# Expert pipeline: order of PSUM evacuation and gating on ScalarE, and semaphore waits of the split gate/up products on TensorE

A Trainium2 kernel in raw Bass, reviewed for correctness before it was run.

## The reference

~~~python
import numpy as np
import jax
import jax.numpy as jnp
def _softmax(x, axis=-1):
    return jax.nn.softmax(x, axis=axis)
def _gelu(x):
    return jax.nn.gelu(x, approximate=True)
def _silu(x):
    return jax.nn.silu(x)
def _sigmoid(x):
    return jax.nn.sigmoid(x)
def _layernorm(x, axis=-1, eps=1e-05):
    m = jnp.mean(x, axis=axis, keepdims=True)
    v = jnp.var(x, axis=axis, keepdims=True)
    return (x - m) / jnp.sqrt(v + eps)
def _scatter_add(tgt, idx, src, axis=0):
    return tgt.at[idx].add(src)
def _segment_sum(src, seg, n):
    return jax.ops.segment_sum(src, seg, n)
kernel_name = 'mk_prb_d1_jaxref_r8_e9d5bd'
def setup_inputs(seed: int=0):
    np.random.seed(seed)
    _w = jnp.asarray
    def _L0_attn_setup():
        import jax, jax.numpy as jnp
        import numpy as np
        EMB, KDIM, B, S = (128, 64, 8, 256)
        key = jax.random.key(seed)
        kx, kq, kk, kv1, kv2 = jax.random.split(key, 5)
        def xavier(k, shape):
            fan_in, fan_out = shape
            lim = (6.0 / (fan_in + fan_out)) ** 0.5
            return jax.random.uniform(k, shape, jnp.float32, -lim, lim)
        return {'x': jax.random.normal(kx, (B, S, EMB), jnp.float32), 'w_q': xavier(kq, (EMB, KDIM)), 'w_k': xavier(kk, (EMB, KDIM)), 'w_v1': xavier(kv1, (EMB, KDIM)), 'w_v2': xavier(kv2, (KDIM, EMB))}
    _L0_attn_in = _L0_attn_setup()
    def _L0_ffn_setup():
        import jax, jax.numpy as jnp
        import numpy as np
        E = 16
        H = 128
        F = 256
        TOP_K = 1
        B, S = (2, 128)
        key = jax.random.key(seed)
        ks = jax.random.split(key, 7)
        s = 0.02
        return {'hidden_states': jax.random.normal(ks[0], (B, S, H), jnp.float32), 'w_router': jax.random.normal(ks[1], (E, H), jnp.float32) * s, 'gate_up_proj': jax.random.normal(ks[2], (E, H, 2 * F), jnp.float32) * s, 'down_proj': jax.random.normal(ks[3], (E, F, H), jnp.float32) * s, 'w_gate': jax.random.normal(ks[4], (F, H), jnp.float32) * s, 'w_up': jax.random.normal(ks[5], (F, H), jnp.float32) * s, 'w_down': jax.random.normal(ks[6], (H, F), jnp.float32) * s}
    _L0_ffn_in = _L0_ffn_setup()
    _d = {'L0_attn_x': _L0_attn_in['x'], 'L0_attn_w_q': _L0_attn_in['w_q'], 'L0_attn_w_k': _L0_attn_in['w_k'], 'L0_attn_w_v1': _L0_attn_in['w_v1'], 'L0_attn_w_v2': _L0_attn_in['w_v2'], 'L0_ffn_w_router': _L0_ffn_in['w_router'], 'L0_ffn_gate_up_proj': _L0_ffn_in['gate_up_proj'], 'L0_ffn_down_proj': _L0_ffn_in['down_proj'], 'L0_ffn_w_gate': _L0_ffn_in['w_gate'], 'L0_ffn_w_up': _L0_ffn_in['w_up'], 'L0_ffn_w_down': _L0_ffn_in['w_down']}
    _x0 = _d['L0_attn_x']
    _d['L0_attn_x'] = jax.random.normal(jax.random.fold_in(jax.random.key(seed), 1), (4, 1024, 128), dtype=_x0.dtype)
    del _x0
    return _d
def reference(L0_attn_x, L0_attn_w_q, L0_attn_w_k, L0_attn_w_v1, L0_attn_w_v2, L0_ffn_w_router, L0_ffn_gate_up_proj, L0_ffn_down_proj, L0_ffn_w_gate, L0_ffn_w_up, L0_ffn_w_down):
    def _L0_attn_ref(x, w_q, w_k, w_v1, w_v2):
        import jax, jax.numpy as jnp
        import numpy as np
        EMB, KDIM, B, S = (128, 64, 8, 256)
        seq = x.shape[1]
        queries = jnp.einsum('bse,ek->bsk', x, w_q)
        keys = jnp.einsum('bse,ek->bsk', x, w_k)
        scale = w_q.shape[1] ** (-0.5)
        scores = jnp.einsum('bqk,bsk->bqs', queries, keys) * scale
        causal = jnp.tril(jnp.ones((seq, seq), dtype=bool))
        scores = jnp.where(causal[None, :, :], scores, -jnp.inf)
        attn = jax.nn.softmax(scores, axis=-1)
        values = jnp.einsum('bsk,ke->bse', jnp.einsum('bse,ek->bsk', x, w_v1), w_v2)
        return jnp.einsum('bqs,bse->bqe', attn, values)
    def _L0_ffn_ref(hidden_states, w_router, gate_up_proj, down_proj, w_gate, w_up, w_down):
        import jax, jax.numpy as jnp
        import numpy as np
        E = 16
        H = 128
        F = 256
        TOP_K = 1
        B, S = (2, 128)
        b, s, h = hidden_states.shape
        x = hidden_states.reshape(-1, h)
        logits = x @ w_router.T
        _, top_idx = jax.lax.top_k(logits, TOP_K)
        mask = jax.nn.one_hot(top_idx, E, dtype=logits.dtype).sum(axis=1)
        scores = jax.nn.sigmoid(logits) * mask
        masked_inputs = scores.T[:, :, None] * x[None, :, :]
        gate_up = jnp.einsum('eth,ehf->etf', masked_inputs, gate_up_proj)
        gate, up = jnp.split(gate_up, 2, axis=-1)
        expert_out = jnp.einsum('etf,efh->eth', up * jax.nn.silu(gate), down_proj)
        shared = jax.nn.silu(x @ w_gate.T) * (x @ w_up.T) @ w_down.T
        out = shared + expert_out.sum(axis=0)
        return out.reshape(b, s, h)
    x = L0_attn_x
    xn = _layernorm(x, axis=-1)
    x = x + _L0_attn_ref(xn, L0_attn_w_q, L0_attn_w_k, L0_attn_w_v1, L0_attn_w_v2) + _L0_ffn_ref(xn, L0_ffn_w_router, L0_ffn_gate_up_proj, L0_ffn_down_proj, L0_ffn_w_gate, L0_ffn_w_up, L0_ffn_w_down)
    return x
_drawn_inputs = setup_inputs
def setup_inputs(seed=0):
    import zlib
    import numpy as np
    out = dict(_drawn_inputs(seed))
    spreads = {}
    factors = {'L0_ffn_w_router': 8.0,
     'L0_ffn_gate_up_proj': 8.0,
     'L0_ffn_down_proj': 8.0,
     'L0_ffn_w_gate': 6.961,
     'L0_ffn_w_up': 6.905,
     'L0_ffn_w_down': 6.879}
    for name, (base, spread) in spreads.items():
        noise = np.random.default_rng([zlib.crc32(name.encode()), seed]).standard_normal(out[name].shape)
        drawn = base * np.exp(spread * noise) if base else spread * noise
        out[name] = jnp.asarray(drawn.astype(out[name].dtype))
    for name, factor in factors.items():
        out[name] = (out[name] * factor).astype(out[name].dtype)
    return out
~~~

## The kernel before

This version passed the check below.

Parts that the change does not touch are left out, as marked.

~~~python
from contextlib import ExitStack
import numpy as np
import concourse.bass as bass
import concourse.mybir as mybir
from concourse.alu_op_type import AluOpType as ALU
ACT = mybir.ActivationFunctionType
AX = mybir.AxisListType
F32 = mybir.dt.float32
F32R = mybir.dt.float32r
BF16 = mybir.dt.bfloat16
I32 = mybir.dt.int32
U32 = mybir.dt.uint32
U16 = mybir.dt.uint16
P = 128
GT = 4
GC = GT * P
EPS = 1e-5
MASKED = -3.0e38
NO_TOKEN = 1 << 20
def build(nc, x, w_small, w_gate_up, w_down, scratch, y_rows, out):
    B, S, EMB = x.shape
    NT = B * S // P
    NG = NT // GT
    BT = S // P
    BG = BT // GT
    NE, FE = w_down.shape[1], w_down.shape[2]
    KD = 64
    FC = FE // P
    NS = scratch.shape[0] // P
    NP = NS // 2
    ID, SCORE, ROW = P, P + 1, P + 2
    VR = KD + NE
    EB = NE // B
# ... lines 34 to 40 left out
    WS = DOWN0 + FC * P
    assert w_small.shape[1] == WS
    STEPS = GT + 2 * GT
    with ExitStack() as ctx:
# ... lines 45 to 66 left out
        vr_all = sb("vr_all", [P, NT, VR])
        weh = sb("weh", [P, NE, 2 * FE], F32R)
        we_raw = nc.alloc_sbuf_tensor_at("we_raw", [P, NE, 2 * FE], F32, offset=top[0])
        wel = sb("wel", [P, NE, 2 * FE], F32R)
        wed = sb("wed", [P, NE, FE])
        identf = sb("identf", [P, P])
# ... lines 73 to 122 left out
        (rt_over,), b_end = overlay(c_end, [("rt_over", [1, NS, NE], F32)])
        d, d_end = overlay(rows_start, [(f"xeh{q}", [P, 2, P], F32R) for q in range(2)]
                           + [(f"xel{q}", [P, 2, P], F32R) for q in range(2)]
                           + [(f"esg{q}", [P, 2, FE], F32) for q in range(2)]
                           + [(f"eh{q}", [P, 2, FE], F32) for q in range(2)]
                           + [(f"eht{q}", [P, 2, FC, P], F32) for q in range(2)])
        xeh, xel, esg, eh, eht = [d[2 * n:2 * n + 2] for n in range(5)]
        y, y_end = overlay(c_end, [(f"y{q}", [P, 2, P], F32) for q in range(NY)])
        h_last, last_end = overlay(max(a_end, b_end, y_end), [(f"h_last{c}", [P, GC], F32) for c in range(FC)])
        assert d_end <= rows_end
        assert max(a_end, b_end, y_end, last_end) <= nc.sbuf_usable_end, (a_end, b_end, y_end, nc.sbuf_usable_end)
        def psum(name, cols):
            return ctx.enter_context(nc.psum_tensor(name, [P, cols], F32))
        big = [psum(f"big{n}", 2 * GC) for n in range(2)]
        mid = [psum(f"mid{n}", GC) for n in range(2)]
        acc = [psum(f"acc{n}", GC) for n in range(2)]
        right = big[1][:, GC:2 * GC]
        def sem(name, n=None):
            if n is None:
                return ctx.enter_context(nc.semaphore(name))
            return [ctx.enter_context(nc.semaphore(f"{name}{i}")) for i in range(n)]
# ... lines 144 to 173 left out
        xe_loaded, info_loaded = sem("xe_loaded", 2), sem("info_loaded", NS // INFO)
        xet_done, xeh_ready, xel_ready = sem("xet_done"), sem("xeh_ready"), sem("xel_ready")
        egu_done, esg_ready, eh_ready = sem("egu_done"), sem("esg_ready"), sem("eh_ready")
        eht_done, eht_ready = sem("eht_done"), sem("eht_ready")
        ey_done, y_ready, y_sent = sem("ey_done"), sem("y_ready"), sem("y_sent", NY)
# ... lines 179 to 185 left out
        def score_block(i):
            at = (i % 2) * GC if i < GT else 0
            return big[i // 2 if i < GT else i % 2], at
        def weighed(b, g, r):
            if b == B - 1 and g == 1:
                return acc[1][:, 0:P] if r == GT - 1 else big[r // 2][:, r % 2 * GC:r % 2 * GC + P]
            return acc[g][:, r * P:(r + 1) * P]
        def flat(ap):
            return ap.rearrange("p a b -> p (a b)")
        def spread(ap, n):
# ... lines 196 to 200 left out
        SENT = [sum(used_tiles for used_tiles in ([2] * (NP - 1) + [1])[r::NY]) for r in range(NY)]
        def rows_at(p):
            return big[0] if isinstance(p, int) and p == 0 else mid[0]
        def used(p):
            return 1 if isinstance(p, int) and p == NP - 1 else 2
        @block.sync
        def _(sp):
# ... lines 208 to 226 left out
            def load_raw(col):
                for half in range(2):
                    at_half = slice(half * KD, (half + 1) * KD)
                    sp.dma_start(q_raw[at_half, :], qk_all[0:KD, bass.ds(col, S)]).then_inc(raw_ready, 16)
                    sp.dma_start(k_raw[at_half, :], qk_all[KD:P, bass.ds(col, S)]
                                 ).then_inc(raw_ready, 16)
            def store(t):
                sp.dma_start(out_tiles[:, bass.ds(t, GT), :], res[:, bass.ds(t, GT), :]).then_inc(out_written, 16)
            for u in range(2):
                sp.wait_ge(qk_kept[u], FIRST + 1)
# ... lines 237 to 253 left out
            def load_rows(first_slot, q):
                sp.dma_start(xe[q][:, :, :],
                             scratch[bass.ds(first_slot, 2 * P), :].rearrange("(v p) r -> p v r", p=P)
                             ).then_inc(xe_loaded[q], 16)
            def load_info(n):
# ... lines 259 to 299 left out
        def _(pool):
# ... lines 301 to 339 left out
            pool.iota(lastf[:, :], pattern=[[-1, NE]], base=NE, channel_multiplier=0,
                      allow_small_or_imprecise_dtypes=True).then_inc(const_made, 1)
            pool.iota(slot_first[:, :], pattern=[[P, NS]], base=0, channel_multiplier=0,
                      allow_small_or_imprecise_dtypes=True).then_inc(const_made, 1)
            pool.iota(rows[:, :, ID].bitcast(I32).rearrange("p (g j) -> p g j", j=GT),
                      pattern=[[GC, NG], [1, GT]], base=0, channel_multiplier=GT).then_inc(const_made, 1)
            def weights_lo(t):
                pool.wait_ge(weh_ready, ON_DVE + ((t + 1) * LOW_PIECE - 1) // (2 * FE) + 1)
                cols = slice(t * LOW_PIECE, (t + 1) * LOW_PIECE)
                experts = slice(ON_DVE, NE)
                pool.tensor_tensor(flat(wel[:, experts, :])[:, cols], flat(we_raw[:, experts, :])[:, cols],
                                   flat(weh[:, experts, :])[:, cols].bitcast(F32), ALU.subtract
                                   ).then_inc(wel_ready, 1)
            def normalize(g):
# ... lines 354 to 356 left out
                for t in range(GT):
                    pool.tensor_scalar(flat(rows[:, bass.ds(t0 + t, 1), 0:P]), flat(res[:, bass.ds(t0 + t, 1), :]),
                                      mean[:, u * GT + t:u * GT + t + 1], rstd[:, u * GT + t:u * GT + t + 1],
                                      ALU.subtract, ALU.mult).then_inc(xn_ready[u], 1)
# ... lines 361 to 368 left out
            for t in range(NT):
                if t >= FLY:
                    pool.wait_ge(row_sent[t % FLY], 16 * (t // FLY))
                pool.indirect_dma_start(scratch, bass.IndirectOffsetOnAxis(ap=slot[:, t:t + 1], axis=0),
                                        rows[:, t, :], None).then_inc(row_sent[t % FLY], 16)
                if t % 2 and t // 2 < PIECES - BEHIND:
# ... lines 375 to 391 left out
            for p in range(NP):
# ... lines 393 to 395 left out
                for t in range(2 * p, 2 * p + used(p)):
# ... lines 397 to 399 left out
                    elif p:
                        if k_column(p - 1) < S:
                            last_keys_hi(k_column(p - 1) + K_PIECE // 2, k_column(p))
                        if 1 < p and k_column(p - 2) < S:
                            last_keys_lo(k_column(p - 2), k_column(p - 1), 2 * p - 1)
                    pool.indirect_dma_start(y_rows, bass.IndirectOffsetOnAxis(ap=slot_info[:, t, 0:1].bitcast(U32), axis=0),
                                            y[p % NY][:, t % 2, :], None, bounds_check=NT * P - 1,
                                            oob_is_err=False).then_inc(y_sent[p % NY], 16)
            for g in range(ON_POOL):
                t = slice(g * GT, (g + 1) * GT)
                pool.wait_ge(att_added[g % BG], FIRST + g // BG + 1)
                pool.wait_ge(y_back[g], 16)
                pool.tensor_tensor(flat(res[:, t, :]), flat(res[:, t, :]), flat(expert_out[:, t, :]), ALU.add
                                   ).then_inc(y_summed, 1)
        @block.vector
        def _(dve):
# ... lines 416 to 420 left out
            def statistics(b, tiles):
                if not (isinstance(b, int) and b == 0):
                    dve.wait_ge(rstd_ready, 2 * b)
                for t in tiles:
                    dve.bn_stats(stats[:, t, :], flat(res[:, bass.ds(b * BT + t, 1), :])
                                 ).then_inc(ln_step, 1)
            def statistics_2(b, u=None):
# ... lines 428 to 448 left out
            def normalize(g):
# ... lines 450 to 452 left out
                for t in range(GT):
                    dve.tensor_scalar(flat(rows[:, bass.ds(t0 + t, 1), 0:P]), flat(res[:, bass.ds(t0 + t, 1), :]),
                                      mean[:, u * GT + t:u * GT + t + 1], rstd[:, u * GT + t:u * GT + t + 1],
                                      ALU.subtract, ALU.mult).then_inc(xn_ready[u], 1)
# ... lines 457 to 461 left out
            def hidden(g, c):
                dve.wait_ge(sg_ready[c], g + 1)
                if g < NG - 1:
                    dve.wait_ge(ffn_done, FIRST + g)
                dve.tensor_tensor((h if g < NG - 1 else h_last)[c][:, :], sg[c][:, :], big[c][:, GC:2 * GC], ALU.mult).then_inc(h_ready[c], 1)
            def add_shared(g):
                b, u = g // 2, g % 2
                dve.wait_ge(ffn_done, FIRST + g + 1)
                r = flat(res[:, bass.ds(g * GT, GT), :])
                dve.tensor_tensor(r, acc[u][:, :], r, ALU.add).then_inc(shared_added[u], 1)
            def top_logit(g):
                b, u = g // 2, g % 2
                dve.wait_ge(vr_kept[u], FIRST + b + 1)
                dve.tensor_reduce(highest[:, bass.ds(g * GT, GT)], vr_all[:, bass.ds(g * GT, GT), KD:VR], AX.X,
                                  ALU.max).then_inc(top_ready, 1)
            def to_score(g):
                b, u = g // 2, g % 2
                t = bass.ds((2 * b + u) * GT, GT)
                dve.wait_ge(tanh_ready, 2 * b + u + 1)
                dve.tensor_scalar(rows[:, t, SCORE], score[:, t], 0.5, 0.5, ALU.mult, ALU.add).then_inc(score_ready, 1)
            def choose(b, part):
                t = bass.ds(b * BT, BT)
                eq, sel, first = hot_eq[:, :, :], hot_sel[:, :, :], hot_first[:, :]
                if part == 0:
# ... lines 486 to 491 left out
                if part == 2:
                    dve.wait_ge(hot_step, 3 * b + 2)
                    dve.tensor_reduce(first, sel, AX.X, ALU.max).then_inc(hot_step, 1)
                if part == 3:
                    dve.wait_ge(hot_step, 3 * b + 3)
# ... lines 497 to 564 left out
            def weights_lo(e):
                dve.wait_ge(weh_ready, e + 1)
                dve.tensor_tensor(flat(wel[:, e:e + 1, :]), flat(we_raw[:, e:e + 1, :]),
                                  flat(weh[:, e:e + 1, :]).bitcast(F32), ALU.subtract).then_inc(wel_ready, 1)
            def split_q_lo(b, half):
                cols = slice(half * S // 2, (half + 1) * S // 2)
# ... lines 571 to 587 left out
            def sum_tiles(part):
                dve.wait_ge(onehot_ready, B)
                e = slice(part * NE // 2, (part + 1) * NE // 2)
                dve.tensor_tensor_scan(flat(upto_tile[:, e, :]), flat(same_expert[:, e, :]), flat(onehot[:, e, :]),
                                       0.0, ALU.mult, ALU.add).then_inc(tiles_summed, 1)
            padded, ends, rounded = (rt_small[:, n, :] for n in range(3))
# ... lines 594 to 603 left out
            def place_tokens():
                dve.wait_ge(ranked, 1)
                dve.tensor_reduce(rt_slots[:, :], mid[0][:, :].rearrange("p (e t) -> p t e", t=NT), AX.X,
                                  ALU.max).then_inc(ranks_used, 1)
                dve.wait_ge(ranks_used, 1)
                dve.tensor_scalar(slot[:, :], rt_slots[:, :], -CHOSEN, None, ALU.add).then_inc(slots_ready, 1)
# ... lines 610 to 653 left out
            def highest_score(b, i):
                dve.wait_ge(s_done, FIRST + b * BT + i + 1)
                buf, at = score_block(i)
                dve.tensor_reduce(negmax[:, i:i + 1], buf[:, at:at + (i + 1) * P], AX.X, ALU.max,
                                  negate=True).then_inc(max_ready, 1)
            def sums(b):
                dve.wait_ge(exp_done, FIRST + b * BT + BT)
# ... lines 661 to 663 left out
            def add_returned(g):
# ... lines 665 to 667 left out
                dve.wait_ge(y_back[g], 16)
                dve.tensor_tensor(flat(res[:, tiles, :]), flat(res[:, tiles, :]), flat(expert_out[:, tiles, :]),
                                  ALU.add).then_inc(last_summed, 1)
            def keep_mixed(b, g):
                dve.wait_ge(pv_done, FIRST + b * STEPS + (STEPS if g else GT))
                dve.tensor_copy(mixed[g][:, :], acc[g][:, :]).then_inc(mixed_kept[g], 1)
            def add_attention(b, g):
# ... lines 675 to 678 left out
                for t in range(GT):
                    r = flat(res[:, b * BT + g * GT + t:b * BT + g * GT + t + 1, :])
                    last = dve.scalar_tensor_tensor(
                        out=r, in0=weighed(b, g, t), scalar=rden[:, g * GT + t:g * GT + t + 1],
                        in1=r, op0=ALU.mult, op1=ALU.add)
                last.then_inc(att_added[g], 1)
            def add_last(t):
# ... lines 686 to 688 left out
                dve.wait_ge(last_out, t + 1)
                r = flat(res[:, NT - GT + t:NT - GT + t + 1, :])
                dve.scalar_tensor_tensor(out=r, in0=weighed(B - 1, 1, t), scalar=rden[:, GT + t:GT + t + 1],
                                         in1=r, op0=ALU.mult, op1=ALU.add).then_inc(last_added, 1)
# ... lines 693 to 744 left out
            def keep_hidden(p, q):
                dve.wait_ge(eht_done, p + 1)
                dve.wait_ge(ey_done, max(p - 1, 0))
                n = used(p)
                dve.tensor_copy(eht[q][:, 0:n, :, :].rearrange("p v c t -> p (v c t)"),
                                mid[1][:, 0:n * FC * P]).then_inc(eht_ready, 1)
            def expert_hidden(p, q):
                dve.wait_ge(esg_ready, p + 1)
                n = used(p)
                for v in range(n):
                    last = dve.scalar_tensor_tensor(out=eh[q][:, v, :], in0=esg[q][:, v, :],
                                                    scalar=slot_info[:, 2 * p + v, 1:2],
                                                    in1=big[q][:, v * GC + FE:(v + 1) * GC], op0=ALU.mult,
                                                    op1=ALU.mult)
                last.then_inc(eh_ready, 1)
            def step(p, q):
                if live(p - 1):
# ... lines 762 to 771 left out
            def rows_lo(p, q):
                dve.wait_ge(xeh_ready, p + 1)
                n = used(p)
                dve.tensor_tensor(flat(xel[q][:, 0:n, :]), rows_at(p)[:, 0:n * P],
                                  flat(xeh[q][:, 0:n, :]).bitcast(F32), ALU.subtract).then_inc(xel_ready, 1)
            rows_lo(0, 0)
            rows_lo(1, 1)
# ... lines 779 to 804 left out
        def _(act):
# ... lines 806 to 816 left out
            def keep_logits(g):
                b, u = g // 2, g % 2
                act.wait_ge(vr_done[u], b + 1)
                act.copy(flat(vr_all[:, g * GT:(g + 1) * GT, :]), mid[0][:, 0:GT * VR]).then_inc(vr_kept[u], 1)
            def keep_qk(g):
                b, u = g // 2, g % 2
                act.wait_ge(qk_done[u], b + 1)
                act.copy(qk_all[:, g * GC:(g + 1) * GC], mid[1][:, :]).then_inc(qk_kept[u], 1)
            def gate(g, c):
                act.wait_ge(gu_done[c], g + 1)
                act.wait_ge(h_ready[c], FIRST + g)
                act.activation(sg[c][:, :], big[c][:, 0:GC], ACT.Silu).then_inc(sg_ready[c], 1)
            def score_tanh(g):
                t = slice(g * GT, (g + 1) * GT)
                act.wait_ge(top_ready, g + 1)
                act.activation(score[:, t], highest[:, t], ACT.Tanh, scale=0.5).then_inc(tanh_ready, 1)
            def weights_hi(e):
                act.wait_ge(we_loaded[e // EB], 16)
                act.copy(flat(weh[:, e:e + 1, :]), flat(we_raw[:, e:e + 1, :])).then_inc(weh_ready, 1)
            def step(g):
                keep_logits(g)
# ... lines 838 to 901 left out
            def rows_hi(p, q):
                act.wait_ge(xet_done, p + 1)
                n = used(p)
                act.copy(flat(xeh[q][:, 0:n, :]), rows_at(p)[:, 0:n * P]).then_inc(xeh_ready, 1)
            def keep_pt(b, *steps):
                for n in steps:
# ... lines 908 to 919 left out
                    act.wait_ge(pv_done, FIRST + B * STEPS)
                cols = slice(part * GC // 2, (part + 1) * GC // 2)
                act.copy(mixed[1][:, cols], (right if part else acc[1])[:, cols]).then_inc(last_kept, 1)
            exp(0, 0, 1, 2, 3, 4)
            keep_pt(0, 0)
            exp(0, 5)
            keep_pt(0, 1)
            exp(0, 6)
            keep_pt(0, 2)
            split_q_hi(1, 0)
            keep_pt(0, 3)
            exp(0, 7)
            split_q_hi(1, 1)
            keep_pt(0, 4, 5)
            keep_mixed(0, 0)
            keep_pt(0, 6)
            exp(1, 0)
            keep_pt(0, 7)
            exp(1, 1, 2, 3)
            keep_pt(0, 8, 9)
            exp(1, 4, 5)
            keep_pt(0, 10, 11)
            exp(1, 6)
            keep_pt(1, 0, 1)
            split_q_hi(2, 0)
            exp(1, 7)
            keep_pt(1, 2, 3, 4, 5)
            split_q_hi(2, 1)
            keep_mixed(1, 0)
            exp(2, 0, 1)
            keep_pt(1, 6)
            exp(2, 2)
            keep_pt(1, 7, 8)
            exp(2, 3)
            keep_pt(1, 9)
            exp(2, 4, 5)
            keep_pt(1, 10, 11)
            keep_pt(2, 0)
            exp(2, 6)
            keep_pt(2, 1, 2)
            exp(2, 7)
            keep_pt(2, 3, 4, 5, 6)
            keep_mixed(2, 0)
            rows_hi(0, 0)
            load_table(ACT.Silu)
            rows_hi(1, 1)
            keep_pt(2, 7)
            def expert_gate(p, q):
                n = used(p)
                act.wait_ge(egu_done, 2 * p + n)
                act.wait_ge(eh_ready, max(p - 1, 0))
                if 2 * p % INFO == 0:
                    act.wait_ge(info_loaded[2 * p // INFO], 16)
                for v in range(n):
                    last = act.activation(esg[q][:, v, :], big[q][:, v * GC:v * GC + FE], ACT.Silu,
                                          scale=slot_info[:, 2 * p + v, 1:2])
                last.then_inc(esg_ready, 1)
            def keep_rows(p):
                act.wait_ge(ey_done, p + 1)
                r, sent = p % NY, p // NY
                if sent:
                    act.wait_ge(y_sent[r], 32 * sent)
                n = used(p)
                act.copy(flat(y[r][:, 0:n, :]), acc[0][:, 0:n * P]).then_inc(y_ready, 1)
            def step(p, q):
                expert_gate(p, q)
                if live(p - 2):
                    keep_rows(p - 2)
                rows_hi(p + 2, q)
                if p == 3:
                    split_q_hi(B - 1, 0)
                if p == 5:
                    split_q_hi(B - 1, 1)
            for p in range(NP - 2):
                step(p, p % 2)
            expert_gate(22, 0)
            keep_rows(20)
            expert_gate(23, 1)
            keep_pt(2, 8)
            load_table(ACT.Exp)
            keep_rows(21)
            exp(3, 0, 1, 2)
            keep_rows(22)
            keep_pt(2, 9)
            exp(3, 3)
            keep_rows(23)
            keep_pt(2, 10, 11)
            exp(3, 4, 5)
            keep_pt(3, 0, 1)
            exp(3, 6)
            keep_pt(3, 2, 3)
            exp(3, 7)
            keep_mixed(3, 0)
            keep_pt(3, 4, 5, 6, 7, 8, 9, 10, 11)
            keep_last(0)
            keep_last(1)
        @block.tensor
        def _(pe):
            def product(dst, weights, moving):
                (wh, wl), (mh, ml) = weights, moving
                pe.matmul(dst, wh, mh, start=True, stop=False)
                pe.matmul(dst, wh, ml, start=False, stop=False)
                return pe.matmul(dst, wl, mh, start=False, stop=True)
            def small(a0, a1):
                return wsh[:, a0 - QK0:a1 - QK0], wsl[:, a0 - QK0:a1 - QK0]
            def warm_up(n):
                for _ in range(n):
                    pe.transpose(mid[0][:, 0:P], identf[:, :], identf[:, :])
            def transpose_x(g):
                b, u = g // 2, g % 2
                if b > 1:
                    pe.wait_ge(shared_added[u], FIRST + b - 1)
                for t in range(GT):
                    pe.wait_ge(xn_ready[u], b * GT + t + 1)
                    last = pe.transpose(acc[u][:, t * P:(t + 1) * P], rows[:, g * GT + t, 0:P], identf[:, :])
                last.then_inc(xt_done[u], 1)
            def project_logits(g):
                b, u = g // 2, g % 2
                pe.wait_ge(xt_kept[u], b + 1)
                pe.wait_ge(vr_kept[1 - u], FIRST + b + u)
                for t in range(GT):
                    dst = mid[0][:, t * VR:(t + 1) * VR]
                    last = pe.matmul(dst, xt[:, t * P:(t + 1) * P], ws_raw[:, 0:VR], start=True, stop=True)
                last.then_inc(vr_done[u], 1)
            def project_qk(g):
                b, u = g // 2, g % 2
                pe.wait_ge(xtl_ready[u], b + 1)
                pe.wait_ge(qk_kept[1 - u], FIRST + b + u)
                product(mid[1][:, :], small(QK0, QK0 + P), (xth[g % XB][:, :], xtl[g % XB][:, :])
                        ).then_inc(qk_done[u], 1)
            def gate_up(g, c, between=None):
                pe.wait_ge(h_ready[c], FIRST + g)
                for n, w0 in enumerate((GATE0, UP0)):
                    last = product(big[c][:, n * GC:(n + 1) * GC], small(w0 + c * P, w0 + (c + 1) * P),
                                   (xth[g % XB][:, :], xtl[g % XB][:, :]))
                    if between and n == 0:
# ... lines 1056 to 1099 left out
            def count():
                pe.wait_ge(const_made, CONSTS)
                pe.wait_ge(tiles_summed, 2)
                pe.wait_ge(qk_kept[1], FIRST + B)
                pe.matmul(mid[1][:, 0:NE], onesb[:, :], upto_tile[:, :, NT - 1], start=True, stop=True
                          ).then_inc(counted, 1)
            def rank():
                pe.wait_ge(starts_step, 4)
                pe.wait_ge(vr_kept[1], FIRST + B)
                pe.matmul(mid[0][:, :], before[:, :], flat(onehot[:, :, :]), start=True, stop=False)
                pe.matmul(mid[0][:, :], onesb[:, :], flat(upto_tile[:, :, :]), start=False, stop=False)
                pe.matmul(mid[0][:, :], chosen[:, :], flat(onehot[:, :, :]), start=False, stop=False)
                pe.matmul(mid[0][:, :], per_row[:, :], spread(starts_b[:, :], NT), start=False, stop=True
                          ).then_inc(ranked, 1)
            project_logits(NG - 2)
# ... lines 1115 to 1128 left out
            def experts(p, q):
                if q == 0:
                    word[0] = pe.value_load(words[0:1, bass.ds(p // 2, 1)])
                e = [pe.snap((word[0] >> (4 * q + n) * CODE) & (NE - 1)) for n in range(4)]
                return e[:2], e[2:]
# ... lines 1134 to 1148 left out
            def score(b, i):
# ... lines 1150 to 1154 left out
                if b == B - 1 and i < GT:
                    pe.wait_ge(eh_ready, NP - 1 + i // 2)
                pe.wait_ge(exp_done, FIRST + b * BT + (-1, -1, 0, 0, 2, 4, 5, 6)[i] if b or i > 1 else FIRST)
                buf, at = score_block(i)
                q = q_hl[:, i * P:(i + 1) * P]
                for k0 in range(0, (i + 1) * P, GC):
                    k1 = min(k0 + GC, (i + 1) * P)
                    dst = buf[:, at + k0:at + k1]
                    pe.matmul(dst, q, k_hi[:, k0:k1], start=True, stop=False)
                    if k1 == (i + 1) * P:
                        pe.matmul(buf[:, at + i * P:at + k1], identb[:, :], causal[:, :], start=False, stop=False)
                    last = pe.matmul(dst, q, k_lo[:, k0:k1], start=False, stop=True)
                last.then_inc(s_done, 1)
            def transposes(b, *steps):
                for n in steps:
                    kb, c0 = block_of(n)
                    g = 0 if n < GT else 1
                    if b == 0 and n == 0:
                        pe.wait_ge(ranks_used, 1)
                    pe.wait_ge(pt_ready, FIRST + max(b * STEPS + n - 1, 0))
                    if b == B - 2 and n == LATER + 1:
                        pe.wait_ge(xel_ready, NP)
# ... lines 1177 to 1183 left out
            def weigh(b, *steps):
                for n in steps:
# ... lines 1186 to 1194 left out
                    half = kb % 2 * KD
                    pe.matmul(acc[g][half:half + KD, c0:GC], flat(vr_all[:, b * BT + kb:b * BT + kb + 1, 0:KD]),
                              pt[n % PTS][:, c0:GC], start=kb < 2, stop=True, skip_group_check=True
                              ).then_inc(pv_done, 1)
            def weigh_last(side, *steps):
                for n in steps:
# ... lines 1201 to 1204 left out
                    half = kb % 2 * KD
                    first, stop = (c0, GC // 2) if side == 0 else (max(c0, GC // 2), GC)
                    dst = acc[1][half:half + KD, first:stop] if side == 0 else right[half:half + KD, first:stop]
                    last = pe.matmul(dst, flat(vr_all[:, (B - 1) * BT + kb:(B - 1) * BT + kb + 1, 0:KD]),
                                     pt[n % PTS][:, first:stop], start=kb < 2, stop=True, skip_group_check=True)
                    if side:
                        last.then_inc(pv_done, 1)
                    elif n == 2 * GT + 1:
                        last.then_inc(left_done, 1)
            def to_output(b, g, r):
                keys = KD if g == 0 and r == 0 else P
                return pe.matmul(weighed(b, g, r), mixed[g][0:keys, r * P:(r + 1) * P], wv2[0:keys, :], start=True,
                                 stop=True, skip_group_check=True)
            def outputs(b, g):
                if b == 0 and g == 0:
# ... lines 1220 to 1227 left out
            down_half(NG - 2, 0)
            scores(0, 0, 1)
            down_half(NG - 2, 1)
            scores(0, 2, 3, 4)
            down_half(NG - 1, 0)
            scores(0, 5)
            transposes(0, 0)
            scores(0, 6)
            down_half(NG - 1, 1)
            transposes(0, 1)
            scores(0, 7)
            transposes(0, 2, 3)
            weigh(0, 0, 1, 2, 3)
            transposes(0, 4, 5)
            scores(1, 0, 1, 2)
            transposes(0, 6)
            scores(1, 3)
            transposes(0, 7, 8)
            weigh(0, 4, 5)
            outputs(0, 0)
            scores(1, 4)
            transposes(0, 9)
            scores(1, 5)
            weigh(0, 6, 7)
            scores(1, 6)
            transposes(0, 10, 11)
            scores(1, 7)
            transposes(1, 0)
            weigh(0, 8, 9)
            transposes(1, 1)
            weigh(0, 10, 11)
            weigh(1, 0, 1)
            transposes(1, 2)
            outputs(0, 1)
            transposes(1, 3, 4)
            scores(2, 0)
            transposes(1, 5)
            scores(2, 1)
            weigh(1, 2, 3, 4, 5)
            scores(2, 2)
            transposes(1, 6)
            scores(2, 3)
            transposes(1, 7, 8)
            outputs(1, 0)
            transposes(1, 9)
            scores(2, 4, 5)
            weigh(1, 6, 7, 8, 9)
            transposes(1, 10)
            scores(2, 6)
            transposes(1, 11)
            transposes(2, 0)
            scores(2, 7)
            transposes(2, 1, 2)
            weigh(1, 10, 11)
            weigh(2, 0, 1, 2)
            transposes(2, 3, 4)
            outputs(1, 1)
            transposes(2, 5, 6)
            transpose_rows(0, 0)
            weigh(2, 3, 4, 5)
            transpose_rows(1, 1)
            outputs(2, 0)
            transposes(2, 7)
            def gate_up(p, q, v, e):
                if v == 0:
                    pe.wait_ge(xel_ready, p + 1)
                    pe.wait_ge(eh_ready, max(p - 1, 0))
                w = [flat(m[:, bass.ds(e[v], 1), :]) for m in (weh, wel)]
                product(big[q][:, v * GC:(v + 1) * GC], (xeh[q][:, v, :], xel[q][:, v, :]), w
                        ).then_inc(egu_done, 1)
            def transpose_hidden(p, q):
                pe.wait_ge(eh_ready, p + 1)
                if p == 0:
                    pe.wait_ge(pt_ready, FIRST + (B - 2) * STEPS + LATER + 1)
                pe.wait_ge(eht_ready, p)
                for v in range(used(p)):
                    for c in range(FC):
                        n = v * FC + c
                        last = pe.transpose(mid[1][:, n * P:(n + 1) * P], eh[q][:, v, c * P:(c + 1) * P],
                                            identf[:, :])
                last.then_inc(eht_done, 1)
            def down(p, q, e):
                pe.wait_ge(eht_ready, p + 1)
                pe.wait_ge(y_ready, p)
                if isinstance(p, int) and p == 0:
                    pe.wait_ge(att_added[0], FIRST + B - 1)
                for v in range(used(p)):
                    for c in range(FC):
                        last = pe.matmul(acc[0][:, v * P:(v + 1) * P], eht[q][:, v, c, :],
                                         flat(wed[:, bass.ds(e[v], 1), c * P:(c + 1) * P]), start=c == 0,
                                         stop=c == FC - 1)
                last.then_inc(ey_done, 1)
            def step(p, q):
                e, e_before = ahead.pop()
                if live(p):
                    for v in range(used(p)):
                        gate_up(p, q, v, e)
                if p + 1 < NP + 2:
                    ahead.append(experts(p + 1, 1 - q))
                if p == 1:
                    weigh(B - 2, LATER - 1, LATER)
                if live(p - 2):
                    down(p - 2, q, e_before)
                if live(p - 1):
                    transpose_hidden(p - 1, 1 - q)
                if live(p + 2):
                    transpose_rows(p + 2, q)
            pe.wait_ge(experts_ready, 1)
            ahead.append(experts(0, 0))
            pe.wait_ge(wel_ready, ON_DVE + PIECES)
            pe.wait_ge(wed_loaded, 16)
            for p in range(NP - 2):
                step(p, p % 2)
            e, e_before = ahead.pop()
            for v in range(2):
                gate_up(NP - 2, 0, v, e)
            ahead.append(experts(NP - 1, 1))
            down(NP - 4, 0, e_before)
            transpose_hidden(NP - 3, 1)
            e, e_before = ahead.pop()
            gate_up(NP - 1, 1, 0, e)
            ahead.append(experts(NP, 0))
            transposes(2, 8)
            scores(3, 0, 1)
            transpose_hidden(NP - 2, 0)
            down(NP - 3, 1, e_before)
            scores(3, 2, 3)
            transpose_hidden(NP - 1, 1)
            _, e_before = ahead.pop()
            ahead.append(experts(NP + 1, 1))
            down(NP - 2, 0, e_before)
            transposes(2, 9)
            scores(3, 4)
            transposes(2, 10)
            _, e_before = ahead.pop()
# ... lines 1363 to 1388 left out
CONSTS = 14
LOW_PIECE = 128
PIECES = 16
BEHIND = 4
ON_DVE = 12
LAST_STORES = ((0, GT - 1), (GT - 1, GT))
HIGH_FROM = (0, 3, 6, 9, 10)
PTS = 4
PROB_ORDER = (0, 1, 2, 7, 3, 4, 5, 6)
XB = 3
CHOSEN = float(1 << 20)
ROUND = float(1 << 30)
CODE = 4
NY = 6
INFO = 8
K_FIRST, K_PIECE = 304, 36
ON_POOL = 2
READ_ORDER = (0, 6, 1, 7, 2, 3, 4, 5)
DVE_ORDER = (6, 7, 2, 3, 4, 5)
LATER = 7
FLY = 4
FIRST = 1
def block_of(n):
    kb = n if n < GT else n - GT
    return kb, (kb if n < GT else max(kb - GT, 0)) * P
def kernel(L0_attn_x, L0_attn_w_q, L0_attn_w_k, L0_attn_w_v1, L0_attn_w_v2, L0_ffn_w_router,
           L0_ffn_gate_up_proj, L0_ffn_down_proj, L0_ffn_w_gate, L0_ffn_w_up, L0_ffn_w_down):
# ... lines 1416 to 1418 left out
    F = L0_ffn_w_down.shape[1]
    E = L0_ffn_down_proj.shape[0]
# ... lines 1421 to 1428 left out
    slot_tiles = n_tokens // P + E
    nc = bacc.Bacc("TRN2", target_bir_lowering=False, num_devices=1)
    arrays = {"x": x, "w_small": w_small, "w_gate_up": np.ascontiguousarray(gate_up),
              "w_down": np.ascontiguousarray(down)}
    args = [nc.dram_tensor(n, a.shape, F32, kind="ExternalInput").ap() for n, a in arrays.items()]
    scratch = nc.dram_tensor("scratch", (slot_tiles * P, P + 2), F32, kind="Internal").ap()
    y_rows = nc.dram_tensor("y_rows", (n_tokens, P), F32, kind="Internal").ap()
    out = nc.dram_tensor("out", x.shape, F32, kind="ExternalOutput").ap()
# ... lines 1437 to 1439 left out
~~~

## The change

The change shortens two waits in the expert loop. On ScalarE, `step` drains the finished down-projection of pair p-2 before it evaluates the gate of pair p, so `acc[0]` is released sooner. On TensorE, `gate_up` starts the two products that need only the high half of the rows (`xeh`) once that half is ready. It waits for the low half (`xel`) only before the third product, so VectorE's subtraction overlaps with matmuls.

~~~diff
--- before.py
+++ after.py
@@ -981,11 +981,11 @@
                     act.wait_ge(y_sent[r], 32 * sent)
                 n = used(p)
                 act.copy(flat(y[r][:, 0:n, :]), acc[0][:, 0:n * P]).then_inc(y_ready, 1)
             def step(p, q):
-                expert_gate(p, q)
                 if live(p - 2):
                     keep_rows(p - 2)
+                expert_gate(p, q)
                 rows_hi(p + 2, q)
                 if p == 3:
                     split_q_hi(B - 1, 0)
                 if p == 5:
@@ -1289,13 +1289,17 @@
             outputs(2, 0)
             transposes(2, 7)
             def gate_up(p, q, v, e):
                 if v == 0:
+                    pe.wait_ge(xeh_ready, p + 1)
+                    pe.wait_ge(eh_ready, max(p - 1, 0))
+                w_hi, w_lo = [flat(m[:, bass.ds(e[v], 1), :]) for m in (weh, wel)]
+                dst = big[q][:, v * GC:(v + 1) * GC]
+                pe.matmul(dst, xeh[q][:, v, :], w_hi, start=True, stop=False)
+                pe.matmul(dst, xeh[q][:, v, :], w_lo, start=False, stop=False)
+                if v == 0:
                     pe.wait_ge(xel_ready, p + 1)
-                    pe.wait_ge(eh_ready, max(p - 1, 0))
-                w = [flat(m[:, bass.ds(e[v], 1), :]) for m in (weh, wel)]
-                product(big[q][:, v * GC:(v + 1) * GC], (xeh[q][:, v, :], xel[q][:, v, :]), w
-                        ).then_inc(egu_done, 1)
+                pe.matmul(dst, xel[q][:, v, :], w_hi, start=False, stop=True).then_inc(egu_done, 1)
             def transpose_hidden(p, q):
                 pe.wait_ge(eh_ready, p + 1)
                 if p == 0:
                     pe.wait_ge(pt_ready, FIRST + (B - 2) * STEPS + LATER + 1)
~~~

## The check

The check is the build for the chip, then a run in the instruction-level simulator with its race detector on. The run must end, and the outputs must be finite and agree with the reference within bounds. The ways it can end:

A. it passes
B. a data race: two accesses to the same memory (SBUF, PSUM or DRAM) that nothing orders, a PSUM bank conflict among them
C. a semaphore race: a wait that different increments can meet, or an increment or clear that is not ordered with a wait and can change what the wait sees
D. deadlock or hang: instructions wait on each other for ever, whether the build finds the cycle, the simulator stops, or the run times out
E. NaN or inf turns up in an output or on the way
F. wrong values: finite, but they differ from the reference by more than the check allows
G. a read of memory that was never written or still holds another tile's data, or an access out of bounds
H. the build refuses the kernel: no space, an operand or instruction that the hardware rules do not allow, or a check of the builder such as low-precision accumulation
I. the chip stops the program with an error

## The review, before the run

**Arithmetic of `gate_up`.** The old `product` issued high×high, high×low, low×high with start/stop flags on the first and last. The new code issues the same three matmuls with the same operands and flags into the same `dst`. `egu_done` still rises once per `v`, on the last matmul. `expert_gate` waits for `2 * p + n`, so the counts agree. Numerics are unchanged.

**`xeh` and `xel`, RAW.** `xeh_ready >= p + 1` covers `rows_hi(p)`. `xel_ready >= p + 1` still precedes the only matmul that reads `xel`. For `v == 1` both waits have already been met in PE program order. Safe.

**`xeh` and `xel`, WAR.** `rows_hi(p + 2, q)` waits for `xet_done`, which comes from `transpose_rows(p + 2, q)`. PE issues that after `gate_up(p)`, and `rows_lo` follows through `xeh_ready`. Safe.

**`big[q]`, steady state (p >= 2).** The earlier readers are `expert_gate(p - 2)` and `expert_hidden(p - 2)`. `eh_ready >= p - 1` covers both, because `expert_hidden` itself waits for `esg_ready`. Rows for p >= 1 are staged in `mid[0]`, a different bank. Safe.

**`big[0]`, first trip.** This place deserves the least trust. `rows_at(p)` returns `big[0]` for p == 0. The transposed rows of pair 0 therefore lie in `big[0][:, 0:256]`, and they have two readers:
- `rows_hi(0, 0)` on ScalarE, which raises `xeh_ready` to 1.
- `rows_lo(0, 0)` on VectorE, which waits for that same `xeh_ready >= 1`, then reads `rows_at(0)[:, 0:n * P]` and raises `xel_ready`.

`gate_up(0, 0, 0, e)` writes `big[0][:, 0:512]` with `start=True`, over those columns. The old `pe.wait_ge(xel_ready, p + 1)` ordered that write after VectorE's read. The new first wait is `xeh_ready >= 1`, and `eh_ready >= 0` is empty. One increment now releases both the VectorE read and the TensorE overwrite. The `xel_ready` wait comes two matmuls too late.

Other waits that might restore the order:
- `experts_ready` and `wed_loaded` concern routing and weights.
- `wel_ready >= 28` counts 12 VectorE and 16 GpSimd pieces. The VectorE ones seem to be issued before `rows_lo(0, 0)`.
- `outputs(2, 0)` appears to follow ScalarE's `keep_mixed(2, 0)`, which precedes `rows_hi(0, 0)`.
- `transposes(2, 7)` does not take the `xel_ready` branch, which is for n == 8.
- `transpose_rows(1, 1)` is not shown. An unconditional `xel_ready >= p` there would close the hole. Pair 1 goes to `mid[0]` and pair 0 to `big[0]`, so pair 1 needs no such wait, and the separate placement suggests both are meant to be staged together.

Without that wait the overlap is real in time as well. PE has only short work left when `rows_hi(0, 0)` completes. The Trainium skill's page on PSUM says a TensorE write and a VectorE access to one bank and quadrant at once is a collision, so this would also be a bank conflict.

**`keep_rows` before `expert_gate`.** `keep_rows(p - 2)` needs `down(p - 2)`, which PE issues after `gate_up(p)`. That needs `rows_hi(p)` from ScalarE step p-2, `eh_ready >= p - 1` from `expert_hidden(p - 2)`, which itself waits for `expert_gate(p - 2)`, and `eht_ready >= p - 1`. None needs `expert_gate(p)`. `y_ready >= p - 2` comes from the previous ScalarE step.

One hidden dependency remains: `down(0)` waits for `att_added[0]`. If VectorE issued `add_attention(2, 0)` after `expert_hidden(2)`, the new order would close a cycle. An issue point before the loop or in an early step is far more likely.

**`y`, `acc[0]`, `esg`.** `keep_rows` keeps its `ey_done` and `y_sent` waits. `expert_gate` keeps `egu_done`, `eh_ready` and `info_loaded`. The tail after the loop does not change. Safe.

**Build.** There are no new tensors or semaphores, and operand shapes are the same.

Chances: A 33%, B 57%, C 1%, D 5%, E 1%, F 2%, G 0.5%, H 0.5%, I 0%.

Forecast: B

## The result

The version failed with a data race.

~~~text
PsumBankConflict: PSUM bank conflict (core 0): PE WRITE(big0) and the earlier DVE READ(big0) both use PSUM bank 0, partitions 0-31, and nothing orders them: the earlier instruction is DVE instruction #232 and engine PE is only synchronized with DVE instructions through #231. Two engines may not access one 2048-byte PSUM bank within the same 32-partition quadrant at the same time, reads included and whether or not their bytes overlap (here partitions 0-127 on DVE and 0-127 on PE): the bank is one single-ported RAM per partition and the hardware does not arbitrate. On trn2 the NEFF runs to completion and NRT reports TRAINIUM_NC_ERROR_TYPE_PSUM_COLLISION (NRT_EXEC_COMPLETED_WITH_ERR, code 1004), a colliding read can return corrupted data and a colliding Activation or DVE write is mostly dropped; measured for every pairing of a PE write, an Activation read or write and a DVE read or write in one block, clean across quadrants and across banks. Order the two with a semaphore wait, or put them on different banks. (neuron-cc's scheduler fences such pairs, in a pass concourse does not run; Tile serializes the accesses to each PSUM bank.)
Prior Instruction I-1234 : DVE TensorTensor wait:S[xeh_ready]>=1 out=[dt.float32r@xel0_138_set:[[256, 128], [1, 256]]] in=[dt.float32@big0_set:[[1024, 128], [1, 256]], dt.float32@xeh0_136_set:[[256, 128], [1, 256]]] op=AluOpType.subtract  update:S[xel_ready]++1
Current Instruction I-3071 :  PE Matmult out=[dt.float32@big0_set:[[1024, 128], [1, 512]]] in=[dt.float32r@weh_54_set:R[PE_tmp_3069][[8192, 128], [1, 512]], dt.float32r@xeh0_136_set:[[256, 128], [1, 128]]] start_tensor_calc=True stop_tensor_calc=False tile_size=(128, 128) tile_position=(0, 0) 
~~~

## The repair

A later version passed the same check. Against the failing version:

~~~diff
--- before.py
+++ after.py
@@ -1284,19 +1284,19 @@
             outputs(1, 1)
             transposes(2, 5, 6)
             transpose_rows(0, 0)
             weigh(2, 3, 4, 5)
             transpose_rows(1, 1)
             outputs(2, 0)
             transposes(2, 7)
             def gate_up(p, q, v, e):
                 if v == 0:
-                    pe.wait_ge(xeh_ready, p + 1)
+                    pe.wait_ge(xel_ready if p == 0 else xeh_ready, p + 1)
                     pe.wait_ge(eh_ready, max(p - 1, 0))
                 w_hi, w_lo = [flat(m[:, bass.ds(e[v], 1), :]) for m in (weh, wel)]
                 dst = big[q][:, v * GC:(v + 1) * GC]
                 pe.matmul(dst, xeh[q][:, v, :], w_hi, start=True, stop=False)
                 pe.matmul(dst, xeh[q][:, v, :], w_lo, start=False, stop=False)
                 if v == 0:
                     pe.wait_ge(xel_ready, p + 1)
                 pe.matmul(dst, xel[q][:, v, :], w_hi, start=False, stop=True).then_inc(egu_done, 1)
             def transpose_hidden(p, q):
~~~

## Why

The fault is the first wait in the rewritten `gate_up`. The old code opened with `pe.wait_ge(xel_ready, p + 1)` when `v == 0`. The new code opens with `pe.wait_ge(xeh_ready, p + 1)` and places the `xel_ready` wait after two matmuls.

The old wait did at least two jobs. It ordered TensorE's read of `xel` after VectorE's write of it. For pair 0 it also ordered TensorE's write of `big[0]` after VectorE's read of `big[0]`. The second job comes from `rows_at`, which returns `big[0]` for p == 0 and `mid[0]` for every other pair.

The order of events for pair 0 is as follows.

1. `transpose_rows(0, 0)` is followed by `rows_hi(0, 0)` on ScalarE, which reads `rows_at(0)[:, 0:n * P]`, that is `big[0]` columns 0 to 255. It raises `xeh_ready` to 1.
2. `rows_lo(0, 0)` on VectorE waits for `xeh_ready >= 1`, reads the same 256 columns, and raises `xel_ready`.
3. `gate_up(0, 0, 0, e)` on TensorE also waits for `xeh_ready >= 1`. Its other wait is `eh_ready >= max(-1, 0) = 0`, which holds nothing. It then writes `big[0]` columns 0 to 511 with `start=True`.

Steps 2 and 3 are released by the same increment, and nothing orders one after the other.

The tool message matches both sides. The prior instruction is a VectorE subtract with `wait:S[xeh_ready]>=1`, output `xel0`, input 256 columns of `big0`, and `update:S[xel_ready]++1`. That wait value gives p = 0. The current instruction is a TensorE matmul of `xeh0` with `weh` into 512 columns of `big0`, with `start_tensor_calc=True stop_tensor_calc=False`. That is the first product, ahead of the delayed wait. It is the `v == 0` one, since by `v == 1` TensorE has already passed `xel_ready >= 1`.

TensorE is said to be synchronized with VectorE through #231, while the read is #232. So no earlier wait on TensorE, including those in left-out lines, covered `rows_lo(0, 0)`.

The repair is one line: `pe.wait_ge(xel_ready if p == 0 else xeh_ready, p + 1)`. For pair 0 the first matmul now waits for the increment that `rows_lo(0, 0)` itself makes. That cures the race, since the read has completed before the write can start. It also still covers `xeh` and ScalarE's read of `big[0]`, because `rows_lo(0, 0)` had waited for `xeh_ready`. For p == 0 the later `xel_ready` wait becomes redundant.

Pairs from 1 on keep the early start. Their rows lie in `mid[0]`, and `gate_up` writes `big[q]`. The passing run shows no missing order there.

The swap of `keep_rows` and `expert_gate` on ScalarE has nothing to do with the fault. The repair leaves it in place and the version passes. The split of `product` into three matmuls also stays.

The evidence does not settle whether the two accesses overlapped in simulated time, or what values pair 0 would have had. It also does not show how much time the early start saves.

## On a chip

Yes, whenever the two accesses coincide: the Trainium skill's page on PSUM says the hardware does not arbitrate a TensorE write against a VectorE read of one bank and quadrant, that the run ends with status 1004, and that the colliding read mostly gets wrong data. Even without an exact collision, a matmul that lands first overwrites the rows that `rows_lo(0, 0)` subtracts from, by the code. Whether the timing on a chip would bring them together is not shown.

## The review in hindsight

The review named the pair of accesses and the right letter. The deciding step was to ask what the removed wait had protected besides `xel`, and to open `rows_at`: "One increment now releases both the VectorE read and the TensorE overwrite." It then listed the other waits that could restore the order, and left one open, an unseen wait in `transpose_rows(1, 1)`. The message closes that one, because TensorE was synchronized only through the VectorE instruction before the read.

One claim went further than the code printed. "Without that wait the overlap is real in time as well" rests on how much TensorE work remains when `rows_hi(0, 0)` completes. The waits inside `outputs` and `transposes` are partly left out, and the message speaks only of missing order. The forecast did not need it.

The deadlock doubt about `att_added[0]` was a fair remainder, and the repaired run, which keeps the ScalarE order, answers it.

## What to carry to other kernels

When a wait is moved later or replaced by one on an earlier stage, list every access that the old wait ordered, not only the operand its semaphore is named after. A wait before a write may be the only thing that holds the write back from another engine's read of the same PSUM bank. Check the first trip separately wherever a helper picks a different buffer for it. Two instructions on different engines that wait for the same increment are not ordered by it.
